# A change to a kernel

A Trainium2 kernel in raw Bass for eight cores. Each change is traced through the code before it is run; then its result is given, and at the end why.

## The inputs

From the reference program:

~~~python
kernel_name = 'mk_lm_tower_d2_tok_ids2048_r4_9e42ef'
~~~

The reference program's inputs, by name, type and shape, before any split over the cores:

~~~text
x: int32 [4, 512]
L0_tok_ts_w: float32 [129]
L0_tok_pos_w: float32 [1023]
L0_attn_wq_a: float32 [384, 512]
L0_attn_q_norm_w: float32 [384]
L0_attn_wq_b: float32 [3072, 384]
L0_attn_wkv_a: float32 [192, 512]
L0_attn_kv_norm_w: float32 [128]
L0_attn_wkv_b: float32 [4096, 128]
L0_attn_wo: float32 [512, 2048]
L0_ffn_w_gate_up: float32 [2816, 512]
L0_ffn_w_down: float32 [512, 1408]
L1_attn_wq: float32 [512, 512]
L1_attn_wk: float32 [512, 256]
L1_attn_wv: float32 [512, 256]
L1_attn_wo: float32 [512, 512]
L1_ffn_c_fc: float32 [512, 2048]
L1_ffn_c_proj: float32 [512, 2048]
~~~

## The kernel

This version passes the check below. Parts that the changes do not touch are left out, as marked.

~~~python
from contextlib import ExitStack
import numpy as np
import concourse.bass as bass
from concourse import mybir
F32 = mybir.dt.float32
F32R = mybir.dt.float32r
BF16 = mybir.dt.bfloat16
I32 = mybir.dt.int32
ALU = mybir.AluOpType
ACT = mybir.ActivationFunctionType
AX = mybir.AxisListType.X
P = 128
NCORES = 8
S = 512
D = 512
TT = S // P
NT = TT
KT = D // P
QT = TT // 2
NH = 16
LORA = 128
QLORA = 384
QK = QLORA // P
ROPE = 64
QKV0 = QLORA + LORA + ROPE
SCALE0 = float(LORA + ROPE) ** -0.5
INTER = 1408
# ... lines 28 to 30 left out
PAIRS, HALVES, HALF = NH // 2, NH, S // 2
# ... lines 32 to 37 left out
MAGIC = 12582912.0
W0_AHEAD = 4
C_ID, C_MASK, C_ROPEK, C_RQ1, C_RK1, C_OWN, C_N = 0, 128, 256, 768, 1024, 1280, 1282
C_ROPEQ, C_ALL = C_N, C_N + 2 * S
def constants(half):
    c = np.zeros((P, C_ALL), np.float32)
    r = np.arange(P)
    c[:, C_ID:C_ID + P] = np.eye(P)
    c[:, C_MASK:C_MASK + P] = np.where(r[None, :] <= r[:, None], 0.0, -1e30)
    pos = np.arange(S, dtype=np.float32)
    inv = (1.0 / 10000.0 ** (np.arange(0, ROPE, 2, dtype=np.float32) / ROPE)).astype(np.float32)
# ... lines 49 to 55 stand in the diff
    ang = (pos[:, None] * inv[None, :]).astype(np.float32)
    cos, sin = np.cos(ang), np.sin(ang)
    t = np.concatenate([np.repeat(cos, 2, 1), np.stack([-sin, sin], -1).reshape(S, HD)], 1)
    t = t.reshape(TT, P, 2 * HD)
    c[:, C_RK1:C_RK1 + TT * 2 * HD] = t.transpose(1, 0, 2).reshape(P, -1)
    t = t[QT * half:QT * (half + 1)] * SCALE1
    c[:, C_RQ1:C_RQ1 + QT * 2 * HD] = t.transpose(1, 0, 2).reshape(P, -1)
    c[:, C_OWN + half] = 1.0
    return c
S_TS, S_QN, S_KV, S_GRP, S_ID32, S_EXT, S_N = 0, 8, 11, 12, 13, 45, 61
def small_rows(ts_w, q_norm_w, kv_norm_w, following):
    c = np.zeros((P, S_N), np.float32)
    r = np.arange(P)
    c[:, S_TS:S_TS + PASSES] = np.repeat(ts_w[:BUCKETS].reshape(PASSES, BPP).T, P // BPP, axis=0)
    c[:, S_QN:S_QN + QK] = q_norm_w.reshape(QK, P).T
    c[:, S_KV] = kv_norm_w
    c[:, S_GRP] = r // 32
    c[:, S_ID32:S_ID32 + 32] = (r[:, None] % 32 == np.arange(32)[None, :])
    c[:, S_EXT:S_EXT + NT * 4] = np.concatenate([following.reshape(NT * 4, 32).T] * 4, 0).view(np.float32)
    return c
def tower_kernel(nc, a, out):
    ctx = ExitStack()
    with ctx:
        def sb(name, shape, dt=F32, c=ctx, side="left"):
            return c.enter_context(nc.sbuf_tensor(name, shape, dt, side=side))
        def sem(name, c=ctx):
            return c.enter_context(nc.semaphore(name))
# ... lines 83 to 88 left out
        PS = ctx.enter_context(nc.psum_tensor("PS", [P, 8, 512], F32))
        H = sb("H", [P, NT, D])
        CST = sb("CST", [P, C_N])
        IDB = sb("IDB", [P, P], BF16)
        MASKB = sb("MASKB", [P, P], BF16)
        STAT = sb("STAT", [P, TT, 6])
        MV = sb("MV", [P, TT, 2])
        NHALF = sb("NHALF", [P, 2 * TT])
# ... lines 97 to 100 left out
        ident = CST[:, C_ID:C_ID + P]
# ... lines 102 to 112 left out
        def barrier(eng, clears=False):
# ... lines 114 to 134 left out
        WQN = sb("WQN", [P, W0_AHEAD, QLORA], F32, arena_l, "right")
# ... lines 136 to 141 left out
        OPS = sb("OPS", [P, NOP, S], F32R, arena_h)
# ... lines 143 to 148 left out
        TRIG = sb("TRIG", [P, 2, S], F32, arena_h)
        PARTS = 2
        SPAN = 4 * S // PARTS
        with ExitStack() as ar:
            XB = sb("XB", [P, S], I32, ar)
            EXTF = sb("EXTF", [P, NT * 4], F32, ar)
            BITS = sb("BITS", [P, 2, 4 * S], I32, ar)
            EXB = sb("EXB", [P, 2, 4 * S], BF16, ar)
            MSK = sb("MSK", [P, PASSES, 4 * S], BF16, ar)
            POSW = sb("POSW", [P, S + D - P], F32, ar)
# ... lines 159 to 164 left out
            SQ = sb("SQ", [P, 2, QLORA + LORA], F32, ar)
# ... lines 166 to 168 left out
            KR = sb("KR", [P, 2, 2, ROPE], F32, ar)
            QL = sb("QL", [P, 2, QLORA], F32, ar)
            CN = sb("CN", [P, 2, LORA], F32, ar)
            KP = sb("KP", [P, 2, 2 * ROPE], F32, ar)
# ... lines 173 to 193 left out
        RAW_Q, RAW_C = PS[:, RAW_BANK, 0:QLORA], PS[:, RAW_BANK, QLORA:QLORA + LORA]
        RAW_K, KP_TURNED = PS[:, ROPE_BANK, 0:ROPE], PS[:, ROPE_BANK, P:2 * P]
        C_TURNED = PS[:, TURN_BANK0, QLORA:QLORA + LORA]
        def part(t, u, x):
# ... lines 198 to 213 left out
        def rope_weights(eng, p):
            eng.dma_start(WR[:, p % 2, :, :], a["wpe"][p].rearrange("(k p) c -> p k c", p=P)).then_inc(wr_loaded[p % 2], 16)
        def split_weights(eng, h):
# ... lines 217 to 222 left out
            eng.tensor_tensor(WL[:, u, :, :], WQ[:, u, :, :], WH[:, u, :, :].bitcast(F32), ALU.subtract)\
               .then_inc(wl_ready, 1)
        def split_rope_weights(eng, p):
# ... lines 226 to 231 left out
            eng.tensor_tensor(WRL[:, u, :, :], WR[:, u, :, :], WRH[:, u, :, :].bitcast(F32), ALU.subtract)\
               .then_inc(rl_ready, 1)
        def e_sync(eng):
# ... lines 235 to 237 left out
            eng.dma_start(POSW[:, :], bass.AP(a["pos_w"].tensor, 0, [[1, P], [1, S + D - P]])).then_inc(s_pos, 16)
# ... lines 239 to 241 left out
            for h in range(NH):
# ... lines 243 to 248 left out
                if h == 8:
# ... lines 250 to 252 left out
                    eng.dma_start(TRIG[:, :, :], a["consts"][:, C_ROPEQ:].rearrange("p (r n) -> p r n", r=2))\
                       .then_inc(trig_loaded, 16)
            eng.wait_ge(trig_loaded, 16)
        def e_pool(eng):
            eng.memset(NHALF[:, :], -0.5).then_inc(s_pre, 1)
            eng.memset(ONES[:, :], 1.0).then_inc(s_pre, 1)
            def value_low(n):
                eng.wait_ge(hi_ready, HIS * (n + 1))
                f = OPS[:, :, n * P:(n + 1) * P]
                eng.tensor_tensor(f[:, VLO, :], CN[:, n % 2, :], f[:, VH, :].bitcast(F32), ALU.subtract).then_inc(vlo_ready, 1)
# ... lines 263 to 265 left out
            def rms(n):
                eng.wait_ge(ssq_ready, 2 * n + 2)
                eng.tensor_scalar(MSQ[:, n, :], SSQ[:, n, :], 1e-6, 1.0, ALU.add, ALU.mult).then_inc(msq_ready, 1)
# ... lines 269 to 286 left out
        def e_act(eng):
            def exponent(n):
                if n >= 2:
                    eng.wait_ge(mask_ready, (n - 1) * PASSES)
                for x in range(PARTS):
                    eng.wait_ge(expo_ready, PARTS * n + x + 1)
                    eng.activation(part(EXB, n % 2, x), part(BITS, n % 2, x), ACT.Relu, bias=-127.0).then_inc(exb_ready, 1)
            def weights(*heads):
                for h in heads:
# ... lines 296 to 299 left out
                    eng.activation(flat(WQKE[:, u, :, :]), PS[:, QK_BANK, 0:QLORA], ACT.Copy).then_inc(wqk_sb, 1)
                    eng.wait_ge(wvo_ps, h + 1)
                    eng.activation(head_out_weights(h), PS[:, VO_BANK, :], ACT.Copy, scale=KVW).then_inc(wvo_sb, 1)
            def xnt(n):
# ... lines 304 to 306 left out
                eng.activation(flat(XNT[:, n % 2, :, :]), PS[:, XT_BANK0, :], ACT.Copy).then_inc(xt_ready, 1)
            def squares(n):
                eng.wait_ge(raw_ps, n + 1)
                eng.activation(SQ[:, n % 2, QLORA:], RAW_C, ACT.Square, scale=LORA ** -0.5,
                               accum_out=SSQ[:, n, 0:1]).then_inc(ssq_ready, 1)
                eng.activation(SQ[:, n % 2, 0:QLORA], RAW_Q, ACT.Square, scale=QLORA ** -0.5,
                               accum_out=SSQ[:, n, 1:2]).then_inc(ssq_ready, 1)
            def latents(n):
# ... lines 315 to 318 left out
                eng.activation(CN[:, n % 2, :], RAW_C, ACT.Copy, scale=RMS[:, n, 0:1]).then_inc(latent_ready, 1)
                eng.activation(QL[:, n % 2, :], RAW_Q, ACT.Copy, scale=RMS[:, n, 1:2]).then_inc(latent_ready, 1)
            def high(n):
                f = OPS[:, :, n * P:(n + 1) * P]
                eng.wait_ge(kt_ps, n + 1)
                eng.activation(f[:, KH, :], KP_TURNED, ACT.Copy).then_inc(hi_ready, 1)
                for k in range(QK):
                    eng.activation(f[:, QH + k, :], PS[:, TURN_BANK0, k * P:(k + 1) * P], ACT.Copy, scale=QNS[:, k:k + 1])\
                       .then_inc(hi_ready, 1)
                eng.activation(f[:, CH_, :], C_TURNED, ACT.Copy, scale=KVW).then_inc(hi_ready, 1)
                eng.activation(f[:, VH, :], CN[:, n % 2, :], ACT.Copy).then_inc(hi_ready, 1)
            eng.dma_start(XB[:, :], a["x"].to_broadcast([P, S])).then_inc(s_ids, 16)
# ... lines 331 to 365 left out
        def e_dve(eng):
            def table_parts():
                k = 0
                for part in range(3):
                    src = TSC if part == 0 else TSR[:, part - 1, :]
                    eng.tensor_copy(TSH[:, part, :], src).then_inc(s_tab, 1)
                    eng.wait_ge(s_tab, k + 1)
                    eng.tensor_copy(TSF[:, part, :], TSH[:, part, :]).then_inc(s_tab, 1)
                    eng.wait_ge(s_tab, k + 2)
                    k += 2
                    if part < 2:
                        eng.tensor_tensor(TSR[:, part, :], src, TSF[:, part, :], ALU.subtract).then_inc(s_tab, 1)
                        k += 1
                        eng.wait_ge(s_tab, k)
                for part in range(3):
                    eng.tensor_tensor(TAB[:, part, :, :], ID32.unsqueeze(1).to_broadcast([P, PASSES, 32]),
                                      TSF[:, part, :].unsqueeze(2).to_broadcast([P, PASSES, 32]), ALU.mult).then_inc(s_tab, 1)
            def expo(n):
                if n >= 2:
                    eng.wait_ge(exb_ready, PARTS * (n - 1))
                for r in range(4):
                    eng.tensor_scalar(BITS[:, n % 2, r * S:(r + 1) * S].bitcast(F32), XB[:, :], EXTF[:, 4 * n + r:4 * n + r + 1],
                                      None, ALU.subtract).then_inc(diff_ready, 1)
                for x in range(PARTS):
                    eng.wait_ge(diff_ready, 4 * n + 4 // PARTS * (x + 1))
                    b = part(BITS, n % 2, x)
                    eng.tensor_scalar(b, b, 1, 24, ALU.logical_shift_left, ALU.logical_shift_right).then_inc(expo_ready, 1)
            def masks(n, q0, q1):
                for q in range(q0, q1):
# ... lines 395 to 398 left out
                    eng.tensor_scalar(MSK[:, q, :], EXB[:, n % 2, :], GRP, float(BPP * q),
                                      ALU.subtract, ALU.is_equal).then_inc(mask_ready, 1)
            def add_pos(n):
# ... lines 402 to 404 left out
                eng.tensor_tensor(H[:, n, :], PS[:, n % 2, :], POSW[:, n * P:n * P + D], ALU.add).then_inc(h_ready, 1)
            def moments(n):
# ... lines 407 to 411 left out
                eng.tensor_scalar(LNS[:, LSQ, n:n + 1], MV[:, n, 1:2], 1e-5, None, ALU.add).then_inc(ln_var_ready, 1)
            def norm(n):
# ... lines 414 to 416 left out
                eng.tensor_scalar(XN[:, n % 2, :], H[:, n, :], MV[:, n, 0:1], LNS[:, LRSTD, n:n + 1], ALU.subtract, ALU.mult)\
                   .then_inc(xn_ready, 1)
            def rope_key(n):
# ... lines 420 to 425 left out
                ropek = CST[:, C_ROPEK + n * 2 * ROPE:C_ROPEK + (n + 1) * 2 * ROPE]
                eng.tensor_tensor(KR[:, u, 0, :], RAW_K, ropek[:, 0:ROPE], ALU.mult).then_inc(kr_done, 1)
                eng.tensor_tensor(KR[:, u, 1, 0:32], RAW_K[:, 32:64], ropek[:, ROPE:ROPE + 32], ALU.mult).then_inc(kr_done, 1)
                eng.tensor_tensor(KR[:, u, 1, 32:64], RAW_K[:, 0:32], ropek[:, ROPE + 32:2 * ROPE], ALU.mult).then_inc(kr_done, 1)
                eng.wait_ge(kr_done, n * 3 + 3)
                for r in range(2):
                    eng.tensor_tensor(KP[:, u, r * ROPE:(r + 1) * ROPE], KR[:, u, 0, :], KR[:, u, 1, :],
                                      ALU.add).then_inc(kp_ready, 1)
            def low(n):
                f = OPS[:, :, n * P:(n + 1) * P]
                eng.wait_ge(hi_ready, HIS * n + 1)
                eng.tensor_tensor(f[:, KLO, :], KP_TURNED, f[:, KH, :].bitcast(F32), ALU.subtract).then_inc(lo_ready, 1)
                eng.wait_ge(hi_ready, HIS * n + QK + 2)
                for k in range(QK):
                    eng.scalar_tensor_tensor(f[:, QLO + k, :], PS[:, TURN_BANK0, k * P:(k + 1) * P], QNS[:, k:k + 1],
                                             f[:, QH + k, :].bitcast(F32), ALU.mult, ALU.subtract).then_inc(lo_ready, 1)
                eng.scalar_tensor_tensor(f[:, CLO, :], C_TURNED, KVW, f[:, CH_, :].bitcast(F32),
                                         ALU.mult, ALU.subtract).then_inc(lo_ready, 1)
# ... lines 444 to 462 left out
            eng.tensor_copy(IDB[:, :], ident).then_inc(s_pre, 1)
# ... lines 464 to 489 left out
        def e_pe(eng):
# ... lines 491 to 503 left out
            def buckets(n, q0, q1):
                for q in range(q0, q1):
# ... lines 506 to 508 left out
                    for part in range(3):
                        for r in range(4):
                            mm = eng.matmul(PS[32 * r:32 * r + 32, n % 2, :], TAB[:, part, q, :],
                                            MSK[:, q, r * S:(r + 1) * S],
                                            start=(q == 0 and part == 0), stop=(q == PASSES - 1 and part == 2))
                    mm.then_inc(mask_used, 1)
            def xt(n):
# ... lines 516 to 520 left out
                for k in range(KT):
                    mm = eng.transpose(PS[:, XT_BANK0, k * P:(k + 1) * P], XN[:, n % 2, k * P:(k + 1) * P], ident)
                mm.then_inc(xt_ps, 1)
            def raw(n, *tiles):
                for k in tiles:
# ... lines 526 to 532 left out
                    eng.matmul(PS[:, RAW_BANK, :], XNT[:, n % 2, k, :], WA[:, k, 0:QLORA + LORA], start=(k == 0), stop=(k == KT - 1))
                    mm = eng.matmul(RAW_K, XNT[:, n % 2, k, :], WA[:, k, QLORA + LORA:], start=(k == 0), stop=(k == KT - 1))
                if k == KT - 1:
                    mm.then_inc(raw_ps, 1)
            def turn(n):
# ... lines 538 to 541 left out
                eng.transpose(KP_TURNED, KP[:, u, :], ident)
                eng.wait_ge(latent_ready, 2 * n + 2)
                eng.transpose(C_TURNED, CN[:, u, :], ident)
                for k in range(QK):
                    mm = eng.transpose(PS[:, TURN_BANK0, k * P:(k + 1) * P], QL[:, u, k * P:(k + 1) * P], ident)
# ... lines 547 to 590 left out
        CUT, RING = INTER // 2, 3
# ... lines 592 to 596 left out
        FW = sb("FW", [P, RING, CUT], F32, arena_q, "right")
# ... lines 598 to 600 left out
        fw_in = [sem("fw_in%d" % i) for i in range(RING)]
# ... lines 602 to 611 left out
        def ring_load(eng, i):
            if i >= RING:
                eng.wait_ge(fw_used, i - RING + 1)
            if i < T1:
                src = a["w_gate_up"].rearrange("(p t) k -> t p k", p=P)[i]
            elif i < NATURAL:
                t, c = divmod(i - T1, 2)
                src = a["w_down"].rearrange("(p t) k -> t p k", p=P)[t][:, c * CUT:(c + 1) * CUT]
            elif i < NATURAL + KT * 4:
                k, c = divmod(i - NATURAL, 4)
                src = a["w1T"][k * P:(k + 1) * P, c * CUT:(c + 1) * CUT]
            else:
                k = i - NATURAL - KT * 4
                src = a["w2T"][k * P:(k + 1) * P, :]
            eng.dma_start(FW[:, i % RING, 0:ring_cols(i)], src).then_inc(fw_in[i % RING], 16)
# ... lines 627 to 641 left out
            else:
                k = i - SUMS // 2
                src = a["c_projT"][k * P:(k + 1) * P, :]
            eng.dma_start(WVO[:, i % SRING, :], src).then_inc(gs_in[i % SRING], 16)
        def sum_act(eng, i):
            w = WVO[:, i % SRING, :]
            eng.wait_ge(gs_in[i % SRING], 16 * (i // SRING + 1))
            eng.activation(w, w, ACT.Abs, accum_out=GABS[:, i:i + 1]).then_inc(gs_used, 1)
        def head_pieces(h):
            if 1 <= h <= SCALE_AT:
                return range(PEAKS * (h - 1), PEAKS * h)
# ... lines 653 to 659 stand in the diff
                   for r in range(2) for c0, c1 in ((0, ROWS1), (ROWS1, ROWS1 + ROWS2))]
            if h == SCALE_AT + 1:
                eng.wait_ge(fw_scale, 2)
                for r in range(2):
                    eng.dma_start(scr[2 * r], FSC[:, r, 0:T1]).then_inc(fw_scr, 16)
                    eng.dma_start(scr[2 * r + 1], FSC[:, r, T1:]).then_inc(fw_scr, 16)
            if h == SCALE_AT + 2:
                eng.wait_ge(fw_scr, 64)
                eng.dma_start(SW[:, :], scale_scr[1:2].to_broadcast([P, ROWS1 + ROWS2])).then_inc(fw_rows, 16)
            if h == NH:
                eng.wait_ge(fw_mul, TURNED)
                eng.dma_start(SW[:, :], scale_scr[0:1].to_broadcast([P, ROWS1 + ROWS2])).then_inc(fw_rows, 16)
        def weight_peak(eng, i):
            eng.wait_ge(fw_in[i % RING], 16 * (i // RING + 1))
            ins = eng.tensor_reduce(FAM[:, i:i + 1], FW[:, i % RING, 0:ring_cols(i)], AX, ALU.max, apply_absolute_value=True)
# ... lines 675 to 690 left out
        def weight_mul(eng, i):
            w = FW[:, i % RING, 0:ring_cols(i)]
            eng.wait_ge(fw_in[i % RING], 16 * (i // RING + 1))
# ... lines 694 to 696 left out
        def weight_round(eng, i):
            eng.wait_ge(fw_mul, i - NATURAL + 1)
            eng.tensor_scalar(piece_rows(i)[1], FW[:, i % RING, 0:ring_cols(i)], MAGIC, MAGIC, ALU.add, ALU.subtract)\
               .then_inc(fw_used, 1)
        def head_muls(h):
            if h < MULS_AT:
                return range(0)
            return range(NATURAL + MULS * (h - MULS_AT), NATURAL + MULS * (h + 1 - MULS_AT))
        def weight_dve(eng, h, j):
            if h < SCALE_AT:
                weight_peak(eng, PEAKS * h + j)
            elif h == SCALE_AT and j == 0:
                weight_scales(eng)
            elif h > MULS_AT and j < MULS:
                weight_round(eng, head_muls(h - 1)[j])
        with ExitStack() as ar:
# ... lines 713 to 724 stand in the diff
            OTL = sb("OTL", [P, 2, S], F32R, ar)
            VOH = sb("VOH", [P, 2, D], F32R, ar)
            VOL = sb("VOL", [P, 2, D], F32R, ar)
        arena_q.close()
        arena_h.close()
        arena_w.close()
        WB = sb("WB", [P, KT, 2 * D])
        WO1 = sb("WO1", [P, KT, D])
        PIECE, PIECES = FF // 2, 4 * KT
        GRING = 3
# ... lines 735 to 753 left out
        def mean_dve(eng):
            eng.wait_ge(mean_ps, 1)
            sums = PS[:, 4, 0:SUMS].rearrange("p (w i) -> p w i", w=2)
            eng.tensor_reduce(WSUM[:, :], sums, AX, ALU.add).then_inc(mean_ready, 1)
# ... lines 758 to 761 left out
        def piece_round(eng, i):
# ... lines 763 to 766 left out
            eng.tensor_scalar(w, w, WSC[:, scale:scale + 1], MAGIC, ALU.mult, ALU.add).then_inc(piece_rounded, 1)
        def piece_cut(eng, i):
            w = GW[:, i % GRING, :]
            eng.wait_ge(piece_rounded, i + 1)
            eng.tensor_scalar(w, w, MAGIC - 1.0, MAGIC + 1.0, ALU.max, ALU.min).then_inc(piece_clipped, 1)
        def piece_out(eng, i):
            if i < PIECES // 2:
                q = CFQ[:, i // 2, (i % 2) * PIECE:(i % 2 + 1) * PIECE]
            else:
                k = 2 * (i - PIECES // 2)
# ... lines 777 to 783 stand in the diff
        ot_ps = sem("ot_ps")
# ... lines 785 to 802 stand in the diff
            return h + 1 + (part or 0)
        def weights_low(eng, h):
            u, (ready, count) = h % 2, vo_at(h)
# ... lines 806 to 811 stand in the diff
                        eng.wait_ge(wqk_out[u], 16 * (NH // 2))
                if h >= 2:
                    eng.wait_ge(wl_ready, h - 1)
                    head_weights(eng, h % 2, h)
                if h % 2 == 0 and h // 2 + 2 < PAIRS:
# ... lines 817 to 828 stand in the diff
                if h < VO_POOL:
                    weights_low(eng, h)
                for i in head_muls(h):
                    weight_mul(eng, i)
                if h + 2 < NH:
                    split_weights(eng, h + 2)
                if h % 2 == 0 and h // 2 + 2 < PAIRS:
                    split_rope_weights(eng, h // 2 + 2)
            for n in range(2):
                rstd_pool(eng, n, MV, f_moments_ready, f_var_ready, f_rstd_ready)
                fx_norm_pool(eng, n)
        def a_dve(eng):
            def query_low(h, u):
                eng.wait_ge(qn_hi, h + 1)
# ... lines 843 to 863 stand in the diff
                eng.tensor_reduce(NMX[:, u, i:i + 1], PS[:, bank, col:col + (i + 1) * P], AX, ALU.max, negate=True)\
                   .then_inc(max_ready, 1)
            def tile_recip(h, u, i):
                eng.wait_ge(p_ready, h * TT + i + 1)
                eng.reciprocal(RSUM[:, u, i:i + 1], SUM[:, u, i:i + 1]).then_inc(rs_ready, 1)
            def turned_low(h, u, i):
                eng.wait_ge(pt_hi, h * 3 + i)
                if i == 1:
                    eng.tensor_tensor(PTL[:, 0, 0:P], PS[:, PTB, 0:P], PTH[:, 0, 0:P].bitcast(F32), ALU.subtract)
                col = P if i == 1 else 0
                eng.tensor_tensor(PTL[:, 0:i + 1, i * P:(i + 1) * P],
                                  PS[:, PTB, col:col + (i + 1) * P].rearrange("p (k q) -> p k q", q=P),
                                  PTH[:, 0:i + 1, i * P:(i + 1) * P].bitcast(F32), ALU.subtract).then_inc(pt_ready, 1)
            def head_out(h, u, part=None):
                q = out_part(part)
                eng.wait_ge(ot_hi, out_count(h, part))
                eng.tensor_tensor(OTL[:, u, q], PS[:, QB, q], OTH[:, u, q].bitcast(F32), ALU.subtract).then_inc(ot_ready, 1)
            rope(0)
            rope_low(0)
            query_low(0, 0)
            rope(1)
            rope_low(1)
            tile_max(0, 0, 0)
            tile_max(0, 0, 1)
            for h in range(NH):
# ... lines 889 to 902 left out
                if h == 0:
                    rope_low(2)
                turned_low(h, u, 1)
                if more:
                    query_low(h + 1, 1 - u)
                if h >= VO_POOL:
                    weights_low(eng, h)
                weight_dve(eng, h, 3)
                turned_low(h, u, 2)
                for j in range(halves_by(h), halves_by(h + 1)):
                    rope(j)
                weight_dve(eng, h, 4)
# ... lines 915 to 925 stand in the diff
            for i in head_muls(NH - 1):
                weight_round(eng, i)
            fx_dve(eng, 0)
        def a_act(eng):
            def query_high(h, u):
                eng.wait_ge(qn_ps, h + 1)
# ... lines 932 to 939 stand in the diff
                    eng.activation(PTH[:, 0, 0:P], PS[:, PTB, 0:P], ACT.Copy)
                col = P if i == 1 else 0
                eng.activation(PTH[:, 0:i + 1, i * P:(i + 1) * P],
                               PS[:, PTB, col:col + (i + 1) * P].rearrange("p (k q) -> p k q", q=P), ACT.Copy).then_inc(pt_hi, 1)
            def tile_exp(h, u, i):
                bank, col = tile_at(u, i)
# ... lines 946 to 952 stand in the diff
            def out_high(h, u, part=None):
                q = out_part(part)
                eng.wait_ge(ot_ps, out_count(h, part))
                eng.activation(OTH[:, u, q], PS[:, QB, q], ACT.Copy).then_inc(ot_hi, 1)
            rope_high(0)
            query_high(0, 0)
            rope_high(1)
            for h in range(NH):
                u, more = h % 2, h + 1 < NH
                tile_exp(h, u, 0)
# ... lines 963 to 966 left out
                tile_exp(h, u, TT - 1)
# ... lines 968 to 980 left out
                for j in range(halves_by(h), halves_by(h + 1)):
# ... lines 982 to 985 left out
        def a_pe(eng):
# ... lines 987 to 993 left out
                    mm = split_product(PS[:, QB, :], (WH[:, u, k, :], WL[:, u, k, :]),
                                       (OPS[:, QH + k, :], OPS[:, QLO + k, :]), k == 0, k == QK - 1)
                mm.then_inc(qn_ps, 1)
            def query_rope(j):
                p, i = divmod(j, 2)
                q = slice(i * HALF, (i + 1) * HALF)
                eng.wait_ge(rl_ready, p + 1)
                for k in range(QK):
                    mm = split_product(rope_psum(j), (WRH[:, p % 2, k, :], WRL[:, p % 2, k, :]),
                                       (OPS[:, QH + k, q], OPS[:, QLO + k, q]), k == 0, k == QK - 1)
# ... lines 1004 to 1010 stand in the diff
                        eng.wait_ge(p_ready, h * TT - 1)
                elif i == 2:
                    if h:
                        eng.wait_ge(p_ready, h * TT)
                else:
                    eng.wait_ge(p_ready, h * TT + 2)
                for r in ((0, 1) if i == 1 else (i,)):
                    w = (r + 1) * P
                    t = slice(r * P, w)
                    bank, col = tile_at(u, r)
                    o = PS[:, bank, col:col + w]
                    split_product(o, (QNH[:, u, t], QNL[:, u, t]), (OPS[:, CH_, 0:w], OPS[:, CLO, 0:w]), True, False)
                    stack = QPS[:, 2 * (p % 2) + e, t]
                    eng.matmul(o, stack, OPS[:, KH, 0:w], start=False, stop=False)
                    eng.matmul(o, stack, OPS[:, KLO, 0:w], start=False, stop=False)
                    mm = eng.matmul(o[:, t], IDB[:, :], MASKB[:, :], start=False, stop=True)
                mm.then_inc(s_ps, 1)
            def turn(h, u, i):
                eng.wait_ge(pn_ready, h * TT + i + 1)
# ... lines 1030 to 1039 stand in the diff
                eng.wait_ge(pt_ready, h * 3 + (1 if part == 0 else 3))
                eng.wait_ge(qp_prod, ROTATIONS * halves_by(h + 1))
                tiles = range(tokens.stop // P)
                for k in tiles:
                    q = slice(max(tokens.start, k * P), tokens.stop)
                    mm = split_product(PS[:, QB, q], (OPS[:, VH, k * P:(k + 1) * P], OPS[:, VLO, k * P:(k + 1) * P]),
                                       (PTH[:, k, q], PTL[:, k, q]), k == 0, k == tiles[-1])
                mm.then_inc(ot_ps, 1)
            def project(h, u, tiles, part=None):
                eng.wait_ge(ot_ready, out_count(h, part))
                eng.wait_ge(*vo_at(h))
                for t in tiles:
                    q = slice(t * P, (t + 1) * P)
# ... lines 1053 to 1061 left out
            for h in range(NH):
# ... lines 1063 to 1075 left out
                for j in range(halves_by(h), halves_by(h + 1)):
                    eng.wait_ge(qn_ready, h + 2)
# ... lines 1078 to 1091 left out
        KT1 = sb("KT1", [P, KVH, S], F32R)
        VB = sb("VB", [P, TT, KVH, HD + 1], F32)
        BXT = sb("BXT", [P, TT, KT, P], F32)
# ... lines 1095 to 1131 left out
        def rstd_pool(eng, n, moments, s_moments, s_v, s_rstd, rows=(LSQ, LRSTD, LNM)):
            sq, rs, nm = (LNS[:, r, n:n + 1] for r in rows)
            eng.wait_ge(s_moments, 2 * n + 2)
            eng.tensor_scalar(sq, moments[:, n, 1:2], 1e-5, 1.0, ALU.add, ALU.mult).then_inc(s_v, 1)
# ... lines 1136 to 1142 left out
        def attention_residual(eng, t):
            eng.wait_ge(w_done, t + 1)
            eng.tensor_tensor(H[:, t, :], PS[:, t, :], H[:, t, :], ALU.add).then_inc(res_done, 1)
            eng.wait_ge(res_done, t + 1)
            moments_dve(eng, t, H, STAT, MV, f_moments_ready)
        def fx_norm_pool(eng, n):
            eng.wait_ge(f_rstd_ready, n + 1)
            eng.tensor_scalar(FXN[:, n, :], H[:, n, :], LNS[:, LNM, n:n + 1], LNS[:, LRSTD, n:n + 1], ALU.add, ALU.mult)\
               .then_inc(f_normed, 1)
        def fx_round_pool(eng, n):
            eng.wait_ge(f_step_ready, 2 * n + 2)
            eng.tensor_scalar(FXN[:, n, :], FXN[:, n, :], LNS[:, LRX, n:n + 1], MAGIC, ALU.mult, ALU.add).then_inc(f_rounded, 1)
        def fx_act(eng, n):
            eng.wait_ge(f_turned_ps, n + 1)
            eng.activation(flat(FXT[:, n, :, :]), PS[:, 0, :], ACT.Copy, bias=-MAGIC).then_inc(f_turned, 1)
# ... lines 1158 to 1164 left out
        def fx_pe(eng, n):
# ... lines 1166 to 1168 left out
            for k in range(KT):
                mm = eng.transpose(PS[:, 0, k * P:(k + 1) * P], FXN[:, n, k * P:(k + 1) * P], ident)
# ... lines 1171 to 1188 left out
        def key_low_dve(eng, n):
            eng.wait_ge(k_high, n + 1)
            k = STKK[:, :, :, :].rearrange("p h (x y) d -> p h x y d", y=2)
            for x in range(2):
                eng.tensor_tensor(k[:, :, x, 1, :], KS[:, :].rearrange("p (h d) -> p h d", d=HD),
                                  k[:, :, x, 0, :].bitcast(F32), ALU.subtract).then_inc(k_low, 1)
        def own_tokens_dve(eng):
            own, other = CST[:, C_OWN:C_OWN + 1], CST[:, C_OWN + 1:C_OWN + 2]
            eng.wait_ge(k_turned, NT)
            eng.tensor_scalar(QXT[:, :, :, :], BXT[:, QT:, :, :], other, None, ALU.mult).then_inc(q_own_ready, 1)
            eng.wait_ge(q_own_ready, 1)
            eng.scalar_tensor_tensor(QXT[:, :, :, :], BXT[:, 0:QT, :, :], own, QXT[:, :, :, :], ALU.mult, ALU.add)\
               .then_inc(q_own_ready, 1)
        def key_sum_pool(eng, n):
# ... lines 1203 to 1205 left out
            eng.tensor_tensor(KS[:, :], KA[:, :], KB[:, :], ALU.add).then_inc(k_rotated, 1)
        def key_norm_pool(eng, n):
# ... lines 1208 to 1210 left out
            eng.tensor_scalar(BXN[:, n % 2, :], H[:, n, :], LNS[:, KNM, n:n + 1], LNS[:, KRSTD, n:n + 1],
                              ALU.add, ALU.mult).then_inc(k_normed, 1)
        def key_inputs_act(eng, n):
            eng.wait_ge(k_turned_ps, n + 1)
            eng.activation(flat(BXT[:, n, :, :]), PS[:, KEY_BANK[n], :], ACT.Copy).then_inc(k_turned, 1)
        def key_values_act(eng, n):
            eng.wait_ge(k_rotations, 3 * n + 3)
            eng.activation(VB[:, n, :, 0:HD], PS[:, KEY_BANK[n], KC:].rearrange("p (h d) -> p h d", d=HD), ACT.Copy).then_inc(k_values_ready, 1)
        def key_high_act(eng, n):
# ... lines 1220 to 1224 left out
            eng.activation(k[:, :, :, 0, :], src.unsqueeze(2).to_broadcast([P, KVH, 2, HD]), ACT.Copy).then_inc(k_high, 1)
        def key_turned_act(eng, n):
            for c in range(KVH // 4):
                eng.wait_ge(k_stack_ps, 2 * n + c + 1)
                eng.activation(KT1[:, 4 * c:4 * c + 4, n * P:(n + 1) * P],
                               PS[:, KTB[c], :].rearrange("p (g q) -> p g q", q=P), ACT.Copy).then_inc(k_stacked, 1)
        def key_inputs_pe(eng, n):
# ... lines 1232 to 1237 left out
            for k in range(KT):
                mm = eng.transpose(PS[:, KEY_BANK[n], k * P:(k + 1) * P], BXN[:, n % 2, k * P:(k + 1) * P], ident)
# ... lines 1240 to 1247 left out
        def key_turn_pe(eng, n):
# ... lines 1249 to 1252 left out
            for c in range(KVH // 4):
                for k in range(4):
                    mm = eng.transpose(PS[:, KTB[c], k * P:(k + 1) * P],
                                       STKK[:, 4 * c + k, :, :].rearrange("p x d -> p (x d)").bitcast(F32), ident)
# ... lines 1257 to 1268 left out
        def f_dve(eng):
# ... lines 1270 to 1281 left out
            def hidden(n, u):
# ... lines 1283 to 1293 left out
                eng.tensor_scalar(HR[:, u, :], HM[:, u, :], FS[:, u, V_RH:V_RH + 1], MAGIC, ALU.mult, ALU.add)\
                   .then_inc(f_hidden_rounded, 1)
            def residual(n, u):
# ... lines 1297 to 1300 left out
                eng.tensor_tensor(H[:, n, :], H[:, n, :], FO[:, :], ALU.add).then_inc(f_out_added, 1)
# ... lines 1302 to 1363 left out
        def f_act(eng):
# ... lines 1365 to 1371 left out
            def hidden_turned(n, u, *pieces):
                if n >= 2:
                    eng.wait_ge(f_down_ps, n - 1)
                for c in pieces:
                    k0, k1 = 4 * c, min(4 * c + 4, IT)
                    eng.wait_ge(f_hidden_ps, HTURNS * n + c + 1)
                    eng.activation(flat(HT[:, u, k0:k1, :]), PS[:, HT_BANK[c], 0:(k1 - k0) * P], ACT.Copy, bias=-MAGIC)\
# ... lines 1379 to 1408 left out
        def f_pe(eng):
# ... lines 1410 to 1422 left out
            def turn(n, u, *pieces):
# ... lines 1424 to 1426 left out
                for c in pieces:
# ... lines 1428 to 1431 left out
                    for k in range(4 * c, min(4 * c + 4, IT)):
                        mm = eng.transpose(PS[:, HT_BANK[c], k % 4 * P:(k % 4 + 1) * P], HR[:, u, k * P:(k + 1) * P], ident)
# ... lines 1434 to 1476 left out
        with ExitStack() as ar:
# ... lines 1478 to 1482 left out
            PE1 = sb("PE1", [P, 3, 2, S], F32, ar)
            PT1 = sb("PT1", [P, 3, 2, S], F32, ar)
# ... lines 1485 to 1509 left out
        def b_dve(eng):
# ... lines 1511 to 1524 left out
            def query_sum(t):
                eng.wait_ge(b_rotations, 3 * t + 3)
                eng.tensor_tensor(RS[:, t, :], RA, RB, ALU.add).then_inc(b_rotated, 1)
            def low(t, g):
                eng.wait_ge(b_high, 2 * t + g + 1)
                h = slice(g * NH // 2, (g + 1) * NH // 2)
                r = RS[:, t, :].rearrange("p (h d) -> p h d", d=HD)[:, h, :]
                eng.tensor_tensor(STK[:, h, 2:4, :], r.unsqueeze(2).to_broadcast([P, NH // 2, 2, HD]),
                                  STK[:, h, 0:2, :].bitcast(F32), ALU.subtract).then_inc(b_low, 1)
            def own_rows():
                eng.wait_ge(own_rows_ready, 1)
                eng.scalar_tensor_tensor(HP, H[:, QT:, :], CST[:, C_OWN + 1:C_OWN + 2], HP, ALU.mult, ALU.add)\
# ... lines 1537 to 1581 left out
        def b_act(eng):
            def high(t, g):
# ... lines 1584 to 1586 left out
                h = slice(g * NH // 2, (g + 1) * NH // 2)
                r = RS[:, t, :].rearrange("p (h d) -> p h d", d=HD)[:, h, :]
                eng.activation(STK[:, h, 0:2, :], r.unsqueeze(2).to_broadcast([P, NH // 2, 2, HD]), ACT.Copy).then_inc(b_high, 1)
            def stacks(t, g):
                for c in range(QCHUNKS // 2 * g, QCHUNKS // 2 * (g + 1)):
                    i = QCHUNKS * t + c
                    eng.wait_ge(b_stack_ps, i + 1)
                    eng.activation(QT1[:, 4 * c:4 * c + 4, t * P:(t + 1) * P],
                                   PS[:, 5 + i % 3, :].rearrange("p (g q) -> p g q", q=P), ACT.Copy).then_inc(b_stacked, 1)
            key_inputs_act(eng, 3)
            eng.activation(HP, H[:, 0:QT, :], ACT.Copy, scale=CST[:, C_OWN:C_OWN + 1]).then_inc(own_rows_ready, 1)
# ... lines 1598 to 1611 left out
            def exps(m):
# ... lines 1613 to 1615 left out
                for r in range(2):
                    eng.activation(PE1[:, m % 3, r, :], PS[:, 2 * (m % 2) + r, :], ACT.Exp,
                                   bias=NM1[:, m % 3, r:r + 1]).then_inc(b_exp_ready, 1)
            def turned(m):
# ... lines 1620 to 1622 left out
                eng.activation(PT1[:, m % 3, 1, :], PS[:, 5, :], ACT.Copy).then_inc(b_turned1, 1)
# ... lines 1624 to 1630 left out
            for t in range(QT):
                eng.wait_ge(b_out_ps, t + 1)
                eng.activation(flat(AOT[:, t % 2, :, :]), PS[:, 4 + t, :], ACT.Copy).then_inc(b_out_turned, 1)
# ... lines 1634 to 1638 left out
        def b_pe(eng):
            def stacks(t):
                for c in range(QCHUNKS):
# ... lines 1642 to 1646 left out
                    for k in range(4):
                        mm = eng.transpose(PS[:, 5 + i % 3, k * P:(k + 1) * P],
                                           STK[:, 4 * c + k, :, :].rearrange("p x d -> p (x d)").bitcast(F32), ident)
# ... lines 1650 to 1674 left out
            def turn(m):
# ... lines 1676 to 1679 left out
                for r in range(2):
                    for c in range(TT):
                        mm = eng.transpose(PS[:, 4 + r, c * P:(c + 1) * P], PE1[:, m % 3, r, c * P:(c + 1) * P], ident)
                mm.then_inc(b_turned_ps, 1)
            def values(m):
# ... lines 1685 to 1689 left out
                for r in range(2):
                    for c in range(TT):
                        mm = eng.matmul(PS[:, 6 + m % 2, r * (HD + 1):(r + 1) * (HD + 1)],
                                        PT1[:, m % 3, r, c * P:(c + 1) * P], VB[:, c, hp, :],
                                        start=(c == 0), stop=(c == TT - 1))
# ... lines 1695 to 1702 left out
            for t in range(QT):
                eng.wait_ge(b_out_ready, UN - 1 + t)
                for k in range(KT):
                    mm = eng.transpose(PS[:, 4 + t, k * P:(k + 1) * P], AO[:, t, k * P:(k + 1) * P], ident)
# ... lines 1707 to 1734 left out
        def g_dve(eng):
            def residual(t):
                eng.wait_ge(b_project_ps, t + 1)
                eng.tensor_tensor(prow(t), PS[:, OUT_BANK[t], :], prow(t), ALU.add).then_inc(b_residual_added, 1)
# ... lines 1739 to 1741 left out
            def norm(n):
                eng.wait_ge(g_rstd_ready, n + 1)
                eng.tensor_scalar(GXN[:, n, :], prow(n), GMV[:, n, 0:1], LNS[:, LRSTD, n:n + 1],
                                  ALU.subtract, ALU.mult).then_inc(g_normed, 1)
            def low(n):
                eng.wait_ge(g_high, n + 1)
                eng.tensor_tensor(GXL[:, n, :], PS[:, XT_BANK[n], :], GXH[:, n, :].bitcast(F32), ALU.subtract).then_inc(g_low, 1)
# ... lines 1749 to 1754 left out
            def rounded(n, c):
                eng.wait_ge(g_square_ready, CHUNKS * n + c + 1)
                q = slice(c * 512, (c + 1) * 512)
                eng.tensor_scalar(GQ[:, n, q], GR1[:, n, q], MAGIC, MAGIC, ALU.add, ALU.subtract).then_inc(g_steps_ready, 1)
# ... lines 1759 to 1762 left out
            def fin(n):
                eng.wait_ge(g_scale_parts, 4 * n + 4)
                eng.wait_ge(g_down_ps, n + 1)
                eng.scalar_tensor_tensor(prow(n), PS[:, PROJ_BANK[n], :], GV[:, n, G_ST:G_ST + 1], prow(n), ALU.mult, ALU.add)\
# ... lines 1767 to 1809 left out
        def g_act(eng):
            def high(n):
                eng.wait_ge(g_turned_ps, n + 1)
                eng.activation(GXH[:, n, :], PS[:, XT_BANK[n], :], ACT.Copy).then_inc(g_high, 1)
# ... lines 1814 to 1821 left out
            def turned(c):
                eng.wait_ge(g_steps_ps, c + 1)
                dst, src = turned_copy(0, c)
                eng.activation(dst, src, ACT.Copy).then_inc(g_steps_turned[0], 1)
# ... lines 1826 to 1844 left out
        def g_pe(eng):
            def xt(n):
                eng.wait_ge(g_normed, n + 1)
                for k in range(KT):
                    mm = eng.transpose(PS[:, XT_BANK[n], k * P:(k + 1) * P], GXN[:, n, k * P:(k + 1) * P], ident)
# ... lines 1850 to 1959 left out
NAMES = {"L0_attn_wq_b": "wq_b", "L0_attn_wkv_b": "wkv_b", "L0_ffn_w_gate_up": "w_gate_up"}
def layouts(inputs):
    g = {v: np.ascontiguousarray(inputs[k]) for k, v in NAMES.items()}
    x = np.asarray(inputs["x"])
    def columns_reversed(w):
        return np.ascontiguousarray(np.asarray(w)[:, ::-1])
    def rows_reversed(w):
        return np.ascontiguousarray(np.asarray(w)[::-1])
    small = [np.asarray(inputs[k]) for k in ("L0_tok_ts_w", "L0_attn_q_norm_w", "L0_attn_kv_norm_w")]
    g["pos_w"] = rows_reversed(inputs["L0_tok_pos_w"])
# ... lines 1970 to 1976 stand in the diff
    g["wqkv"] = rows_reversed(np.concatenate([inputs["L1_attn_wq"], inputs["L1_attn_wk"], inputs["L1_attn_wv"]], 1))
    g["wo1"] = columns_reversed(inputs["L1_attn_wo"])
    g["c_fc"] = rows_reversed(inputs["L1_ffn_c_fc"])
    g["c_projT"] = columns_reversed(np.asarray(inputs["L1_ffn_c_proj"]).T)
    cores = []
    for core in range(NCORES):
        own = dict(g)
        seq = x[core // 2]
        own["consts"] = constants(core % 2)
        own["x"] = np.ascontiguousarray(seq[None, ::-1])
        own["small"] = small_rows(*small, np.concatenate([seq[1:], seq[-1:]]))
        cores.append(own)
    return cores
def kernel(**inputs):
# ... lines 1991 to 2001 left out
    rows = np.concatenate([r.results[c]["out_0"][:, ::-1] for c in range(NCORES)], 0)
    return rows.reshape(NCORES // 2, S, D)
~~~

## The check

Each version is built for the chip and then run in the instruction-level simulator with its race detector on. The run must end, and the outputs must be finite and agree with the reference within bounds. A version can fail by a data race, a semaphore race, a deadlock, NaN or inf, wrong values, a read of memory that it has not written, or a refusal by the build. The simulator fills memory that was never written with NaN and refuses most reads of bytes that still belong to an earlier tile.

## Change 1, to the kernel above

~~~diff
--- before.py
+++ after.py
@@ -49,7 +49,7 @@
     ang = (pos[:, None] * inv[None, :]).astype(np.float32)
     cos, sin = np.cos(ang), np.sin(ang)
     c[:, C_ROPEQ:C_ROPEQ + S] = np.concatenate([cos] * 4, 1).T
-    c[:, C_ROPEQ + S:C_ALL] = np.concatenate([sin, -sin] * 2, 1).T
+    c[:, C_ROPEQ + S:C_ALL] = np.concatenate([sin, sin, -sin, -sin], 1).T
     k = np.concatenate([cos, cos, -sin, sin], 1).reshape(TT, P, 2 * ROPE)
     c[:, C_ROPEK:C_ROPEK + TT * 2 * ROPE] = k.transpose(1, 0, 2).reshape(P, -1)
     inv = (1.0 / 10000.0 ** (np.arange(0, HD, 2, dtype=np.float32) / HD)).astype(np.float32)
@@ -653,7 +653,8 @@
             return head_muls(h - 1)
         def weight_sync(eng, h):
             for i in head_pieces(h):
-                ring_load(eng, i)
+                if i >= RING:
+                    ring_load(eng, i)
             for i in head_sums(h - 1):
                 sum_load(eng, i)
             scr = [scale_scr[r:r + 1, c0:c1].rearrange("o (p t) -> (o p) t", p=P)
@@ -713,12 +714,13 @@
             QNH = sb("QNH", [P, 2, S], F32R, ar)
             QNL = sb("QNL", [P, 2, S], F32R, ar)
             QPC = sb("QPC", [P, HALF], F32, ar)
-            QPF = sb("QPF", [P, HALF], F32, ar)
+            QPF = sb("QPF", [P, 2, HALF], F32R, ar)
+            QPH = sb("QPH", [P, 2, HALF], F32R, ar)
             QPS = sb("QPS", [P, 4, S], F32R, ar)
             NMX = sb("NMX", [P, 2, TT], F32, ar)
             SUM = sb("SUM", [P, 2, TT], F32, ar)
             RSUM = sb("RSUM", [P, 2, TT], F32, ar)
-            PR = sb("PR", [P, TT, S], F32, ar)
+            PR = sb("PR", [P, TT * (TT + 1) // 2 * P], F32, ar)
             PTH = sb("PTH", [P, TT, S], F32R, ar)
             PTL = sb("PTL", [P, TT, S], F32R, ar)
             OTH = sb("OTH", [P, 2, S], F32R, ar)
@@ -777,7 +779,7 @@
                 q = flat(CPQ[:, k:k + 2, :])
             eng.wait_ge(piece_clipped, i + 1)
             eng.activation(q, GW[:, i % GRING, :], ACT.Copy, bias=-MAGIC).then_inc(piece_used, 1)
-        qn_hi = sem("qn_hi"); qp_prod = sem("qp_prod"); qp_sum = sem("qp_sum"); qp_hi = sem("qp_hi")
+        qn_hi = sem("qn_hi"); qp_prod = sem("qp_prod"); qp_sum = sem("qp_sum"); qp_hi = sem("qp_hi"); qp_low = sem("qp_low")
         qn_ready = sem("qn_ready"); qp_ready = sem("qp_ready")
         s_ps = sem("s_ps"); max_ready = sem("max_ready"); p_ready = sem("p_ready"); rs_ready = sem("rs_ready")
         pn_ready = sem("pn_ready"); pt_ps = sem("pt_ps"); pt_hi = sem("pt_hi"); pt_ready = sem("pt_ready")
@@ -785,18 +787,28 @@
         ot_ready = sem("ot_ready"); ot_hi = sem("ot_hi"); vo_hi = sem("vo_hi")
         vo_ready = [sem("vo_ready_pool"), sem("vo_ready_vector")]; w_done = sem("w_done"); res_done = sem("res_done")
         SB, PTB, QB = 4, 6, 7
-        HALF_AHEAD, ROTATIONS = 3, 5
+        HALF_AHEAD, ROTATIONS, MOVES = 3, 3, 8
         def tile_at(u, i):
             return (SB + 1 - u, 0) if i == 2 else (SB + u, P if i == 1 else 0)
         def rope_psum(j):
             return PS[:, 1 + j if j < HALF_AHEAD else QB, 0:HALF]
         def halves_by(h):
             return min(HALVES, HALF_AHEAD + h)
-        def rope_stack(j, e):
+        def probs(i):
+            return PR[:, i * (i + 1) // 2 * P:(i + 1) * (i + 2) // 2 * P]
+        def rope_move(eng, j):
             p, i = divmod(j, 2)
-            return QPS[:, 2 * (p % 2) + e, i * HALF:(i + 1) * HALF]
-        def rows_of(e):
-            return slice(e * ROPE, (e + 1) * ROPE)
+            eng.wait_ge(qp_low, j + 1)
+            if p >= 2:
+                eng.wait_ge(s_ps, 3 * (2 * p - 2))
+            for y, part in enumerate((QPH, QPF)):
+                for e in range(2):
+                    for x in range(2):
+                        to, r = y * ROPE + x * ROPE // 2, x * ROPE + e * ROPE // 2
+                        eng.dma_start(QPS[to:to + ROPE // 2, 2 * (p % 2) + e, i * HALF:(i + 1) * HALF],
+                                      part[r:r + ROPE // 2, j % 2, :]).then_inc(qp_ready, 16)
+        def rope_ready(eng, halves):
+            eng.wait_ge(qp_ready, 16 * MOVES * halves)
         def out_part(part):
             return slice(0, S) if part is None else slice(part * HALF, (part + 1) * HALF)
         def out_count(h, part):
@@ -806,6 +818,10 @@
             eng.wait_ge(vo_hi, h + 1)
             eng.tensor_tensor(VOL[:, u, :], head_out_weights(h), VOH[:, u, :].bitcast(F32), ALU.subtract).then_inc(ready, 1)
         def a_sync(eng):
+            for i in range(RING):
+                ring_load(eng, i)
+            for j in range(HALF_AHEAD - 1):
+                rope_move(eng, j)
             for h in range(NH):
                 if h == 2:
                     for u in range(2):
@@ -817,12 +833,13 @@
                     eng.wait_ge(rl_ready, h // 2 + 1)
                     rope_weights(eng, h // 2 + 2)
                 weight_sync(eng, h)
+                if HALF_AHEAD - 1 <= h + 1 < HALVES:
+                    rope_move(eng, h + 1)
             weight_sync(eng, NH)
         def a_pool(eng):
             def normalise(h, u, i):
                 eng.wait_ge(rs_ready, h * TT + i + 1)
-                eng.tensor_scalar(PR[:, i, 0:(i + 1) * P], PR[:, i, 0:(i + 1) * P], RSUM[:, u, i:i + 1],
-                                  1.0, ALU.mult, ALU.mult).then_inc(pn_ready, 1)
+                eng.tensor_scalar(probs(i), probs(i), RSUM[:, u, i:i + 1], 1.0, ALU.mult, ALU.mult).then_inc(pn_ready, 1)
             for h in range(NH):
                 for i in range(TT):
                     normalise(h, h % 2, i)
@@ -843,21 +860,22 @@
                 eng.tensor_tensor(QNL[:, u, :], PS[:, QB, :], QNH[:, u, :].bitcast(F32), ALU.subtract).then_inc(qn_ready, 1)
             def rope(j):
                 q = slice((j % 2) * HALF, (j % 2 + 1) * HALF)
+                full = QPF[:, j % 2, :].bitcast(F32)
                 eng.wait_ge(qp_ps, j + 1)
                 if j:
-                    eng.wait_ge(qp_ready, 2 * j)
+                    eng.wait_ge(qp_sum, j)
+                if j >= 2:
+                    rope_ready(eng, j - 1)
                 eng.tensor_tensor(QPC[:, :], rope_psum(j), TRIG[:, 0, q], ALU.mult).then_inc(qp_prod, 1)
-                for r in range(0, P, ROPE // 2):
-                    other = r ^ (ROPE // 2)
-                    eng.tensor_tensor(QPF[other:other + ROPE // 2, :], rope_psum(j)[r:r + ROPE // 2, :],
-                                      TRIG[r:r + ROPE // 2, 1, q], ALU.mult).then_inc(qp_prod, 1)
+                for r in (0, ROPE):
+                    eng.tensor_tensor(full[ROPE - r:2 * ROPE - r, :], rope_psum(j)[r:r + ROPE, :],
+                                      TRIG[r:r + ROPE, 1, q], ALU.mult).then_inc(qp_prod, 1)
                 eng.wait_ge(qp_prod, ROTATIONS * (j + 1))
-                eng.tensor_tensor(QPF[:, :], QPF[:, :], QPC[:, :], ALU.add).then_inc(qp_sum, 1)
+                eng.tensor_tensor(full, full, QPC[:, :], ALU.add).then_inc(qp_sum, 1)
             def rope_low(j):
-                eng.wait_ge(qp_hi, 2 * j + 2)
-                for e in range(2):
-                    eng.tensor_tensor(rope_stack(j, e)[rows_of(1 - e), :], QPF[rows_of(e), :],
-                                      rope_stack(j, e)[rows_of(e), :].bitcast(F32), ALU.subtract).then_inc(qp_ready, 1)
+                eng.wait_ge(qp_hi, j + 1)
+                eng.tensor_tensor(QPF[:, j % 2, :], QPF[:, j % 2, :].bitcast(F32), QPH[:, j % 2, :].bitcast(F32),
+                                  ALU.subtract).then_inc(qp_low, 1)
             def tile_max(h, u, i):
                 bank, col = tile_at(u, i)
                 eng.wait_ge(s_ps, h * 3 + max(i, 1))
@@ -915,11 +933,11 @@
                 if not more:
                     head_out(h, u, 0)
                 turned_low(h, u, 3)
-                for j in range(halves_by(h), halves_by(h + 1)):
-                    rope_low(j)
                 if more:
                     tile_max(h + 1, 1 - u, 0)
                     tile_max(h + 1, 1 - u, 1)
+                for j in range(halves_by(h), halves_by(h + 1)):
+                    rope_low(j)
             for t in range(2):
                 attention_residual(eng, t)
             head_out(NH - 1, 1, 1)
@@ -932,8 +950,9 @@
                 eng.activation(QNH[:, u, :], PS[:, QB, :], ACT.Copy).then_inc(qn_hi, 1)
             def rope_high(j):
                 eng.wait_ge(qp_sum, j + 1)
-                for e in range(2):
-                    eng.activation(rope_stack(j, e)[rows_of(e), :], QPF[rows_of(e), :], ACT.Copy).then_inc(qp_hi, 1)
+                if j >= 2:
+                    rope_ready(eng, j - 1)
+                eng.activation(QPH[:, j % 2, :], QPF[:, j % 2, :].bitcast(F32), ACT.Copy).then_inc(qp_hi, 1)
             def turned_high(h, u, i):
                 eng.wait_ge(pt_ps, h * 3 + i)
                 if i == 1:
@@ -946,7 +965,7 @@
                 if i == 0 and h:
                     eng.wait_ge(pt_ps, h * 3)
                 eng.wait_ge(max_ready, h * TT + max(i, 1) + 1)
-                eng.activation(PR[:, i, 0:(i + 1) * P], PS[:, bank, col:col + (i + 1) * P], ACT.Exp,
+                eng.activation(probs(i), PS[:, bank, col:col + (i + 1) * P], ACT.Exp,
                                bias=NMX[:, u, i:i + 1], accum_out=SUM[:, u, i:i + 1]).then_inc(p_ready, 1)
             def weights_high(h, u):
                 eng.activation(VOH[:, u, :], head_out_weights(h), ACT.Copy).then_inc(vo_hi, 1)
@@ -1004,7 +1023,7 @@
                 mm.then_inc(qp_ps, 1)
             def scores(h, u, i):
                 p, e = divmod(h, 2)
-                eng.wait_ge(qp_ready, 2 * (2 * p + (1 if i == 1 else 2)))
+                rope_ready(eng, 2 * p + (1 if i == 1 else 2))
                 if i == 1:
                     eng.wait_ge(qn_ready, h + 1)
                     if h:
@@ -1030,10 +1049,10 @@
                 if 3 * h + i > 1:
                     eng.wait_ge(pt_ready, h * 3 + i - 1)
                 if i == 1:
-                    eng.transpose(PS[:, PTB, 0:P], PR[:, 0, 0:P], ident)
+                    eng.transpose(PS[:, PTB, 0:P], probs(0), ident)
                 col = P if i == 1 else 0
                 for k in range(i + 1):
-                    mm = eng.transpose(PS[:, PTB, col + k * P:col + (k + 1) * P], PR[:, i, k * P:(k + 1) * P], ident)
+                    mm = eng.transpose(PS[:, PTB, col + k * P:col + (k + 1) * P], probs(i)[:, k * P:(k + 1) * P], ident)
                 mm.then_inc(pt_ps, 1)
             def values(h, part=None):
                 tokens = out_part(part)
@@ -1970,7 +1989,8 @@
     g["woT"] = columns_reversed(np.asarray(inputs["L0_attn_wo"]).T)
     g["waT"] = rows_reversed(np.concatenate([inputs["L0_attn_wq_a"], inputs["L0_attn_wkv_a"]], 0).T)
     wpe = np.asarray(inputs["L0_attn_wq_b"]).reshape(NH, LORA + ROPE, QLORA)[:, LORA:]
-    g["wpe"] = np.ascontiguousarray(wpe.reshape(NH // 2, 2 * ROPE, QLORA).transpose(0, 2, 1))
+    wpe = wpe.reshape(NH // 2, 2, 2, ROPE // 2, QLORA).transpose(0, 4, 2, 1, 3)
+    g["wpe"] = np.ascontiguousarray(wpe.reshape(NH // 2, QLORA, 2 * ROPE))
     g["w1T"] = rows_reversed(np.asarray(inputs["L0_ffn_w_gate_up"]).T)
     g["w_down"] = rows_reversed(inputs["L0_ffn_w_down"])
     g["w2T"] = columns_reversed(np.asarray(inputs["L0_ffn_w_down"]).T)
~~~

### Trace

1. The hunks, in order.
- `constants`: the sign rows of `C_ROPEQ + S` become sin, sin, -sin, -sin.
- `weight_sync`: ring loads with `i < RING` are skipped there.
- Buffers: `QPF` becomes [P,2,HALF] F32R, `QPH` of the same shape is new, and `PR` is packed to 10*P columns.
- Semaphores: `qp_low` is new.
- Constants: `ROTATIONS` 5 to 3, `MOVES` 8.
- Helpers: `probs`, `rope_move` and `rope_ready` replace `rope_stack` and `rows_of`.
- `a_sync`: three ring loads and moves 0 and 1 come first, then move h+1 at the end of heads 1 to 14.
- `normalise`, `tile_exp`, `turn`: they use `probs`.
- `rope`, `rope_low`, `rope_high`: slot `j % 2`, two cross products, one high and one low. `rope_low` now follows the `tile_max` calls.
- `scores`: waits through `rope_ready`.
- `layouts`: `wpe` rows are reordered.

2. Layout. The transpose `(0, 4, 2, 1, 3)` gives columns x*64 + e*32 + d, where x is the half of a head's rope and e the head. Does the sign table match? Rows 0..63 (x=0) are multiplied by sin into rows 64..127, and rows 64..127 (x=1) by -sin into rows 0..63. Row x=0 then holds x0*cos - x1*sin, and row x=1 holds x1*cos + x0*sin. The cosine repeats every 32 rows, so it fits unchanged. This is the intended rotation.

3. Gather. `to, r = y * ROPE + x * ROPE // 2, x * ROPE + e * ROPE // 2`. For e=1, x=1, y=0: source rows 96..127 go to rows 32..63. High parts fill rows 0..63 and low parts rows 64..127. `KP` repeats the key in both halves, so the contraction gives high plus low against `KH` and `KLO`. Eight transfers per half agree with `MOVES` = 8. Each destination row is written once per e.

4. Space. `QPF` grows from 1024 to 2048 bytes, `QPH` adds 2048, and `PR` falls from 8192 to 5120 bytes. The net change is 0. `probs(3)` covers 6*128 to 10*128, the exact end of `PR`; `probs(0)` covers 0 to 128. The tiles are disjoint.

5. Rotation operands. Each cross product takes one PSUM input and one SBUF input starting at the same partition (0 or 64), with the output at the other. Only one tensor comes from PSUM, as required. The counts are 1 + 2 = 3 = `ROTATIONS`. `values` waits for `ROTATIONS * halves_by(h + 1)`, which follows the new constant. `rope` waits `qp_sum` >= j before `QPC` is overwritten, which covers the previous sum's read.

6. Can the Sync queue stall the rotation? Moves 0 and 1 need `qp_low` 1 and 2. Vector makes these before its head loop, and the printed lines show no wait there on anything later in the Sync queue. At head 1, loads 3 and 4 need `fw_used` 1 and 2, then move 2 needs `qp_low` 3 from head 0. The peaks of head 0 have pieces 0 to 2 loaded up front. `rope(4)` in head 1 waits for three moves, and move 2 stands at the end of Sync's head 1. A middle trip: move 4 at Sync head 3 waits `s_ps` >= 6, the scores of heads 0 and 1, and `rope(6)` in Vector's head 3 needs it; neither encircles the other. The last is move 15 at head 14, needed by head 14's scores. All sixteen halves are moved, and no cycle shows.

7. Reuse of `QPS`. Move 4 writes the pair slot of p=0 after `s_ps` 6, so both heads that read it have finished. Move 14 waits `s_ps` >= 36, heads 0 to 11, whose last pair used that slot. Closed by `eng.wait_ge(s_ps, 3 * (2 * p - 2))`.

8. The completion count. `rope_move` ends every transfer with `.then_inc(qp_ready, 16)`, for all j, on one semaphore. `rope_ready(eng, halves)` waits for 128*halves. Can increments of a later half satisfy an earlier half's wait?
- Sync issues move 0 after `qp_low` 1 and move 1 after `qp_low` 2. Between them Sync waits on nothing that move 0 completes.
- Does the producer of `qp_low` 2 wait for move 0? `rope(1)` and `rope_high(1)` take `rope_ready` only `if j >= 2`. `rope_low(1)` waits `qp_hi` 2. None of them waits.
- So all sixteen transfers of moves 0 and 1 can be in flight, with a total of 256.
- `scores(0, u, 1)` waits `rope_ready(eng, 1)`, that is 128. Seven transfers of move 0 and one of move 1 give 128 as well, as do partial per-engine increments.

9. Does queue order save it? All moves leave the Sync queue, but the Trainium skill's DMA page says completion is not FIFO per issuing engine. It also warns that two DMAs in flight sharing one semaphore can fill a lower threshold with the later one's increments. These 32-partition copies spread over several engines that finish independently. Nothing closes the question.

10. Steady state. `rope(j)` for j >= 2 waits 128*(j-1), meaning moves 0..j-2. Move j-1 needs `qp_low` j, and for p >= 2 also `s_ps`, both of which precede `rope(j)` where j is at least 3, so it may be in flight. For `rope(4)`: the wait is 384, while moves 2 and 3 can both be open. Move 3 needs `qp_low` 4, already given in head 0, and Sync head 2 does not wait for move 2's completion. `rope_high(4)` has the same wait before overwriting `QPH` slot 0, which move 2 reads. Does any wait hold move 3 until move 2 is done? `rope_move(3)` has only `qp_low` and, at p=1, no `s_ps` wait. The other printed waits of Sync head 2 (`fw_used`, `wl_ready`, `rl_ready`, `wqk_out`) do not count `qp_ready`.

11. The full-count waits fare better: `scores` with `rope_ready(2p+2)` is exact while no later move is open, but later moves run ahead of it too. Elsewhere in the same phase `fw_in` and `gs_in` are kept per slot; `qp_ready` is not.

12. Weighing. Layout, signs, space, packing and queue order hold. The fault is the one `qp_ready` for overlapping moves: the wait at 128 in the first scores can be met by different increments, and behind it stands the unordered read of `QPS` and the rewrite of `QPF` and `QPH`. The semaphore itself is the first thing at fault, met already with moves 0 and 1. The forecast is a semaphore race.

Verdict before the run: it fails with a semaphore race (chance of passing: 14 in 100).

### Result

The version was refused by the build.

~~~text
ValueError: only gpsimd can initiate dmas that cast (dtypes that differ, or float32r to float32r), but attempted to cast in_=AP(tensor=SBTensorHandle(name='QPH', shape=VecI64([128, 2, 256]), dtype=dt.float32r, base_partition=0, manual_sbuf_range=None, manual_base_name=None, donated_from=None), offset=0, ap=[[512, 32], [1, 256]], const_val=None, runtime_checks=(), dep_tracking_offset=None) to out=AP(tensor=SBTensorHandle(name='QPS', shape=VecI64([128, 4, 512]), dtype=dt.float32r, base_partition=0, manual_sbuf_range=None, manual_base_name=None, donated_from=None), offset=0, ap=[[2048, 32], [1, 256]], const_val=None, runtime_checks=(), dep_tracking_offset=None)
  line 1920, in tower_kernel: @block.sync
  line 1925, in _: a_sync(eng)
  line 824, in a_sync: rope_move(eng, j)
  line 808, in rope_move: eng.dma_start(QPS[to:to + ROPE // 2, 2 * (p % 2) + e, i * HALF:(i + 1) * HALF],
~~~

## Trying a fix

The build refuses the first transfer of `rope_move`: `in_` is `QPH`, shape [128, 2, 256], float32r, and `out` is `QPS`, shape [128, 4, 512], float32r. The change declares `QPH` and `QPF` as F32R and copies both into F32R `QPS` with `eng.dma_start` on Sync. The message counts float32r to float32r as a cast, which only gpsimd may issue. Because `QPF` goes through the same call, both copies need a plain F32 view at each end. The bytes are already rounded by `rope_high` and `rope_low`, so Sync can keep the copy. Step 8 also holds: moves 0 and 1 share `qp_ready`, so a wait for 128 can be met by move 1. One semaphore per `j % 2` is needed, since `rope(j)` waits for move j-2 before `qp_low` releases move j.

~~~diff
--- before.py
+++ after.py
@@ -781,5 +781,5 @@
             eng.activation(q, GW[:, i % GRING, :], ACT.Copy, bias=-MAGIC).then_inc(piece_used, 1)
         qn_hi = sem("qn_hi"); qp_prod = sem("qp_prod"); qp_sum = sem("qp_sum"); qp_hi = sem("qp_hi"); qp_low = sem("qp_low")
-        qn_ready = sem("qn_ready"); qp_ready = sem("qp_ready")
+        qn_ready = sem("qn_ready"); qp_ready = [sem("qp_ready%d" % i) for i in range(2)]
         s_ps = sem("s_ps"); max_ready = sem("max_ready"); p_ready = sem("p_ready"); rs_ready = sem("rs_ready")
         pn_ready = sem("pn_ready"); pt_ps = sem("pt_ps"); pt_hi = sem("pt_hi"); pt_ready = sem("pt_ready")
@@ -806,8 +806,11 @@
                     for x in range(2):
                         to, r = y * ROPE + x * ROPE // 2, x * ROPE + e * ROPE // 2
-                        eng.dma_start(QPS[to:to + ROPE // 2, 2 * (p % 2) + e, i * HALF:(i + 1) * HALF],
-                                      part[r:r + ROPE // 2, j % 2, :]).then_inc(qp_ready, 16)
+                        eng.dma_start(QPS[to:to + ROPE // 2, 2 * (p % 2) + e, i * HALF:(i + 1) * HALF].bitcast(F32),
+                                      part[r:r + ROPE // 2, j % 2, :].bitcast(F32)).then_inc(qp_ready[j % 2], 16)
         def rope_ready(eng, halves):
-            eng.wait_ge(qp_ready, 16 * MOVES * halves)
+            for u in range(2):
+                count = (halves + 1 - u) // 2
+                if count:
+                    eng.wait_ge(qp_ready[u], 16 * MOVES * count)
         def out_part(part):
             return slice(0, S) if part is None else slice(part * HALF, (part + 1) * HALF)
~~~

Both ends of the copy are F32, so no cast is left. Each half adds 128 to its own semaphore, eight halves give 1024 on each, and `rope_ready` splits its argument accordingly. A later move of a slot starts only after the earlier one was counted, so no uncounted increment races. The risks are a build rule that float32r matmul operands must come from a rounding writer, one more semaphore, and the earlier ring loads against left-out lines. Chance of passing: 70 in 100.

The patched version passed the check.

The run confirms that the version builds and passes with its race detector on; it was not run on a chip. The `F32` views cure the refusal, and Sync keeps the eight transfers per half. The split of `qp_ready` makes each wait count only moves of one parity. It holds back nothing extra in `rope` and `rope_high`: from j = 3 on, one of the two waits inside `rope_ready` is new and the other repeats one that the call for the previous half made. No run tested the split alone. Because the patched version builds, no other DMA from Sync or Activation makes such a cast.

## Why change 1 failed

The rule stands in the message and in the DMA page of the Trainium skill: cast is SWDGE only, and a float32r source is read as float32, so a float32r destination always casts. Before the change no DMA wrote `QPS`: `rope_high` filled it with `eng.activation` and `rope_low` with `eng.tensor_tensor`, and the rule does not bind compute instructions.

On a chip. The build refuses this version, so no program exists and nothing reaches a chip.

The trace in hindsight. No step asked whether the new DMA operands are legal. Step 3 quoted the row arithmetic of `rope_move` and checked only the gather, and step 5 tested operands for the Vector products alone. Step 1 had already noted the new F32R buffers, and equal dtypes do not rule out a cast here.

Steps 8 to 10 describe a real weakness: increments of move 1 are ordered neither after the wait for 128 nor after the increments of move 0 that it counts. The build stopped before any run could show it. In the patched version each parity has its own semaphore, and a later move of that parity is issued only after the earlier one was counted. Step 12 ranked a run-time fault first, though a build refusal precedes any run.

To carry over. When a change adds a DMA from Sync or Activation, check both operand dtypes before any ordering. Dtypes that differ make a cast, and so does a float32r destination even when the source is float32r; only GpSimd may issue a cast. Where the source bytes are already rounded, viewing both sides as float32 copies the same bytes without a cast.
